# A change to a kernel

A Trainium2 kernel in raw Bass. Each change is traced through the code before it is run; then its result is given, and at the end why.

## The inputs

From the reference program:

~~~python
kernel_name = 'mk_gnn_resnorm_d1_gnn_r8_99b27d'
_drawn_inputs = setup_inputs
def setup_inputs(seed: int=0):
    np.random.seed(seed)
    _w = jnp.asarray
    def _rec_inputs():
        import jax
        import jax.numpy as jnp
        _gk = jax.random.key(seed)
        x = -0.0003713 + 1 * jax.random.normal(jax.random.fold_in(_gk, 1), (6250, 128), jnp.float32)
        _s = jax.random.randint(jax.random.fold_in(_gk, 2), (100000,), 0, 6250, jnp.int32)
        _d = jax.random.randint(jax.random.fold_in(_gk, 3), (100000,), 0, 6250, jnp.int32)
        _loop = jnp.arange(6250, dtype=jnp.int32)
        src = jnp.concatenate([_s, _d, _loop])
        dst = jnp.concatenate([_d, _s, _loop])
        _o = jnp.argsort(dst, stable=True)
        src = src[_o]
        dst = dst[_o]
        edge_attr_128 = 5.93493e-05 + 1.00006 * jax.random.normal(jax.random.fold_in(_gk, 11), (206250, 128), jnp.float32)
        return (x, src, dst, edge_attr_128)
    x, src, dst, edge_attr_128 = _rec_inputs()
    def _L0_gnn_setup():
        import jax, jax.numpy as jnp
        import numpy as np
        N_NODES = 12500
        N_EDGES = 75000
        HIDDEN = 128
        key = jax.random.key(seed)
        ks = jax.random.split(key, 12)
        s = 0.05
        x = jax.random.normal(ks[0], (N_NODES, HIDDEN), dtype=jnp.float32)
        edge_index = jax.random.randint(ks[1], (2, N_EDGES), 0, N_NODES, dtype=jnp.int64)
        edge_features = jax.random.normal(ks[2], (N_EDGES, HIDDEN), dtype=jnp.float32)
        global_feat = jax.random.normal(ks[3], (1, HIDDEN), dtype=jnp.float32)
        W_c = jax.random.normal(ks[4], (3 * HIDDEN, HIDDEN), dtype=jnp.float32) * s
        b_c = jnp.zeros((HIDDEN,), dtype=jnp.float32)
        W1 = jax.random.normal(ks[5], (HIDDEN, HIDDEN), dtype=jnp.float32) * s
        b1 = jnp.zeros((HIDDEN,), dtype=jnp.float32)
        W2 = jax.random.normal(ks[6], (HIDDEN, HIDDEN), dtype=jnp.float32) * s
        b2 = jnp.zeros((HIDDEN,), dtype=jnp.float32)
        W3 = jax.random.normal(ks[7], (HIDDEN, HIDDEN), dtype=jnp.float32) * s
        b3 = jnp.zeros((HIDDEN,), dtype=jnp.float32)
        return {'x': x, 'edge_index': edge_index, 'edge_features': edge_features, 'global_feat': global_feat, 'W_c': W_c, 'b_c': b_c, 'W1': W1, 'b1': b1, 'W2': W2, 'b2': b2, 'W3': W3, 'b3': b3}
    _L0_gnn_all = _L0_gnn_setup()
    _L0_gnn_in = {k: v for k, v in _L0_gnn_all.items() if k in ('global_feat', 'W_c', 'b_c', 'W1', 'b1', 'W2', 'b2', 'W3', 'b3')}
    del _L0_gnn_all
    return {'x': x, 'src': src, 'dst': dst, 'edge_attr_128': edge_attr_128, 'L0_gnn_global_feat': _L0_gnn_in['global_feat'], 'L0_gnn_W_c': _L0_gnn_in['W_c'], 'L0_gnn_b_c': _L0_gnn_in['b_c'], 'L0_gnn_W1': _L0_gnn_in['W1'], 'L0_gnn_b1': _L0_gnn_in['b1'], 'L0_gnn_W2': _L0_gnn_in['W2'], 'L0_gnn_b2': _L0_gnn_in['b2'], 'L0_gnn_W3': _L0_gnn_in['W3'], 'L0_gnn_b3': _L0_gnn_in['b3']}
def setup_inputs(seed=0):
    import zlib
    import numpy as np
    out = dict(_drawn_inputs(seed))
    spreads = {'L0_gnn_b_c': (0.0, 0.8),
     'L0_gnn_b1': (0.0, 0.8),
     'L0_gnn_b2': (0.0, 0.303),
     'L0_gnn_b3': (0.0, 0.1)}
    factors = {}
    for name, (base, spread) in spreads.items():
        noise = np.random.default_rng([zlib.crc32(name.encode()), seed]).standard_normal(out[name].shape)
        drawn = base * np.exp(spread * noise) if base else spread * noise
        out[name] = jnp.asarray(drawn.astype(out[name].dtype))
    for name, factor in factors.items():
        out[name] = (out[name] * factor).astype(out[name].dtype)
    return out
~~~

## The kernel

This version passes the check below. Parts that the changes do not touch are left out, as marked.

~~~python
import concourse.bass as bass
from concourse import mybir
from contextlib import ExitStack
def gnn_bucketed_edge_sum_mlp_layernorm(nc, x, xT, src, feats, glob, W_c, b_c, W1, b1, W2, b2, W3, b3, out):
    fp32, f16, i32 = mybir.dt.float32, mybir.dt.float16, mybir.dt.int32
    ALU = mybir.AluOpType
    ACT = mybir.ActivationFunctionType
    AX = mybir.AxisListType
    P = 128
    N, D = x.shape
    E = src.shape[0]
    TP = 128
    COLS = E // TP
    REST = E - COLS * TP
    TILES = COLS + 1
    ROWS = 3
    TPB = 2
    NBAT = TILES // TPB
    SLOTS = 120
    K = -(-N // P)
    KS = K + 1
    ROWF = D + 1
    BLK = ROWS * ROWF
    CB = 4
    XS = 4
    BODY = CB * XS
# ... lines 27 to 33 stand in the diff
    TURNS = JB // STREAMS
    HALF = JB // 2
    GAP = ROWS
# ... lines 37 to 43 stand in the diff
    TSHIFT = 9
    assert TROWS == 1 << TSHIFT
    STEPS = -(-((E + K * (STREAMS * GAP + TROWS - 1)) // TROWS) // MS) * MS
    SURE = -(-(E + K * STREAMS * GAP) // TROWS)
    MOST = (E + K * (STREAMS * GAP + TROWS - 1)) // TROWS
    SPARE = 512
    SPT = 12
    SPARES = -(-(MOST - SURE) // SPT)
# ... lines 52 to 54 left out
    ENDS = -(-KS // AT_ONCE)
    FILLS = SPARES + ENDS
    END_GAP = GAP - 1 + PIECE
    assert FILLS <= BODIES and PIECES % 32 == 0
    FAR = (SPT * SPARES + 1) * TROWS
    JUNK = (MOST + 2) * TROWS + FAR + STREAMS * SPARE
    DROWS = JUNK + P * PIECE
    UNIT = 3
    RUNITS = ROWF // UNIT
# ... lines 64 to 71 left out
    buckets = nc.dram_tensor("buckets", (DROWS, ROWF), fp32, kind="Internal").ap()
    units = buckets.rearrange("r (u w) -> (r u) w", w=UNIT)
# ... lines 74 to 76 left out
    with ctx:
        def sb(name, shape, dt=fp32):
            return ctx.enter_context(nc.sbuf_tensor(name, shape, dt))
        def sem(name):
            return ctx.enter_context(nc.semaphore(name))
# ... lines 82 to 88 left out
        block_no = sb("block_no", [P, P], f16)
# ... lines 90 to 102 left out
        arena_words = max(2 * TILES + TILES // 2 + XS * CB * TPB * ROWF + 4 * TPB * ROWS * SLOTS + STREAMS * BLK + 5 * JB + STEPS,
# ... lines 104 to 110 left out
        ids_i = carve(TILES, i32)
        local1 = carve(TILES)
        key16 = carve(TILES // 2, f16)
        feat = carve(XS * CB * TPB * ROWF).rearrange("p (s t f) -> p s t f", s=XS, f=ROWF)
        perm = carve(4 * TPB * ROWS * SLOTS).rearrange("p (s t n) -> p s t n", s=4, t=TPB)
        rows = carve(STREAMS * BLK).rearrange("p (s n) -> p s n", s=STREAMS)
        border = carve(JB)
        count_f = carve(JB)
        incl_f = carve(JB)
        tmp_f = carve(JB)
        whole16 = carve(JB // 2, f16)
        pair16 = carve(HALF // 2, f16)
# ... lines 123 to 133 stand in the diff
        small = sb("small", [P, 12])
        small_i = sb("small_i", [P, 2], i32)
        small16 = sb("small16", [P, 1], f16)
        gap_at = sb("gap_at", [P, STREAMS], i32)
# ... lines 138 to 140 left out
        fill_at = sb("fill_at", [P, FILLS])
        fill_now = sb("fill_now", [P, 1], i32)
        window = sb("window", [1, STEPS], i32)
        slot_f = sb("slot_f", [P, 2, CB * TPB])
        picked = sb("picked", [P, CB * TPB, K])
        reach = sb("reach", [P, RS, P], f16)
        index = sb("index", [P, XS, CB], i32)
# ... lines 148 to 191 left out
        ps = ctx.enter_context(nc.psum_tensor("ps", [P, 8, 512], fp32))
        CNT, BOFF, RISE, SMALL, PAIRS, WINDOW = 0, 2, 0, 6, 7, 3
        MOVED, RANK, GOTO = 0, 4, 6
# ... lines 195 to 225 left out
        places_made = sem("places_made")
# ... lines 227 to 242 left out
        feats_loaded = [sem(f"feats_loaded{s}") for s in range(XS)]
# ... lines 244 to 251 left out
        rows_ready = sem("rows_ready")
        reach_made = sem("reach_made")
        reach_used = sem("reach_used")
        index_ready = sem("index_ready")
# ... lines 256 to 262 stand in the diff
        apart_made = sem("apart_made")
        last_marked = sem("last_marked")
        summed = sem("summed")
        evicted = sem("evicted")
# ... lines 267 to 304 left out
        exp_done = [sem(f"exp{n}_done") for n in (1, 2)]
        log_done = [sem(f"log{n}_done") for n in (1, 2)]
        hidden = [sem(f"hidden{n}_ready") for n in (1, 2)]
        def wait(eng, s, value):
# ... lines 309 to 317 stand in the diff
            return min(CB, NBAT - c * CB)
        block = ctx.enter_context(nc.Block())
        @block.sync
        def _(sp):
            sp.dma_start(ids_i[0:TP, 0:COLS], src_v).then_inc(ids_loaded, 16)
            sp.wait_ge(pads_set, 1)
            sp.dma_start(ids_i[0:REST, COLS:TILES], src[COLS * TP:E].rearrange("(p t) -> p t", t=1))\
              .then_inc(ids_loaded, 16)
            def load(c, s):
                n = CB * TPB * ROWF
                sp.dma_start(feat[0:TP, s, :, :].rearrange("p t f -> p (t f)"), feats_v[:, bass.ds(c * n, n)])\
                  .then_inc(feats_loaded[s], 16)
            for s in range(XS):
                load(s, s)
            sp.wait_ge(zeros_set, 1)
# ... lines 333 to 340 stand in the diff
            for s in range(XS):
                reload(1, s)
            with sp.Fori(2, BODIES) as i:
# ... lines 344 to 349 stand in the diff
            s, n = c % XS, (NBAT - c * CB) * TPB - 1
            sp.dma_start(feat[0:REST, s, n, :], feats[COLS * TP:E, :]).then_inc(rest_loaded, 16)
# ... lines 352 to 359 stand in the diff
                             buckets[bass.ds(s * TROWS, TROWS), :].rearrange("(p r) f -> p (r f)", r=QR))\
                  .then_inc(members_loaded[m], 16)
            for m in range(MS):
                load_members(m, m)
            for c, (t0, nt) in enumerate(chunks):
                with sp.Fori(1 + c * TURN_X, 1 + (c + 1) * TURN_X if c < NCH - 1 else STEPS // MS) as i:
                    for m in range(MS):
                        sp.wait_ge(summed, i * MS + (m + 1 - MS))
                        load_members(i * MS + m, m)
                sp.dma_start(xt[:, t0 * NP_:(t0 + nt) * NP_], xT[:, t0 * NP_:(t0 + nt) * NP_])\
                  .then_inc(xt_loaded, 16)
            for c, (t0, nt) in enumerate(chunks):
                if c < NCH - 1:
                    sp.wait_ge(normed, t0 + nt)
                else:
                    sp.wait_ge(last_normed, nt)
                for a, b in ((0, 112), (112, NP_)):
                    sp.dma_start(out_v[a:b, t0:t0 + nt, :],
                                 xn[a:b, t0 * D:(t0 + nt) * D].rearrange("p (t f) -> p t f", f=D))\
                      .then_inc(out_sent, 16)
            sp.wait_ge(out_sent, 32 * NCH)
        @block.gpsimd
        def _(pool):
# ... lines 383 to 388 left out
            pool.memset(gap_rows[:, :], float(GAP)).then_inc(consts_set, 1)
            pool.memset(far_rows[:, :], -0.5 * ROWS).then_inc(consts_set, 1)
# ... lines 391 to 413 left out
            pool.memset(count_f[:, :], 0.0).then_inc(ones_set, 1)
# ... lines 415 to 420 left out
            for o in range(STREAMS):
                pool.indirect_dma_start(
                    units, bass.IndirectOffsetOnAxis(ap=gap_at[0:K, o:o + 1], axis=0),
                    zero_src[0:K, 0:(GAP if o < STREAMS - 1 else END_GAP) * ROWF], None).then_inc(scattered[o], 16)
            pool.wait_ge(last_zeroed, 16)
            def fill(i, n):
                pool.wait_ge(fill_taken, i + 1)
                if not isinstance(i, int):
                    pool.nop(nofuse=True)
                pool.indirect_dma_start(
                    units, bass.IndirectOffsetOnAxis(ap=fill_now[:, :], axis=0),
                    zero_src[:, 0:n * ROWF], None).then_inc(filled, 16)
            def scatter(i, k):
                s, b = k // CB % XS, k % CB
                o = k % STREAMS
# ... lines 436 to 461 stand in the diff
                scatter_body(i)
                fill(i, SPT * QR)
# ... lines 464 to 473 stand in the diff
                into = sums[:, bass.ds(first, P)]
                pool.wait_ge(evicted, s + 1)
                wait(pool, added, s)
                pool.nop(nofuse=True)
                pool.tensor_tensor(into, into, staged[:, m % 4, :], ALU.add).then_inc(added, 1)
            for m in range(MS):
                add_sums(m, m)
            with pool.Fori(1, STEPS // MS) as i:
                for m in range(MS):
                    add_sums(i * MS + m, m)
            def rstd(c):
# ... lines 485 to 489 left out
                pool.tensor_tensor(sq, r0, r0, ALU.mult).then_inc(newt_a, 1)
                pool.wait_ge(newt_a, c + 1)
                pool.tensor_tensor(br, sq, v, ALU.mult).then_inc(newt_b, 1)
                pool.wait_ge(newt_b, c + 1)
                pool.tensor_scalar(sq, br, -0.5, 1.5, ALU.mult, ALU.add).then_inc(newt_c, 1)
                pool.wait_ge(newt_c, c + 1)
                pool.tensor_tensor(r, sq, r0, ALU.mult).then_inc(rstd_ready, 1)
                pool.wait_ge(rstd_ready, c + 1)
                pool.wait_ge(mean_ready, c + 1)
                pool.tensor_tensor(br, less_mean[0:NP_, s, 0:nt], r, ALU.mult).then_inc(shift_ready, 1)
            def normalise(c):
                t0, nt = chunks[c]
                pool.wait_ge(shift_ready, c + 1)
                for t in range(nt):
                    part = xn[:, (t0 + t) * D:(t0 + t + 1) * D]
                    pool.tensor_scalar(part, part, newt[0:NP_, c % 2, 2, t:t + 1], newt[0:NP_, c % 2, 1, t:t + 1],
                                       ALU.mult, ALU.add).then_inc(normed, 1)
# ... lines 507 to 511 left out
        def _(dve):
# ... lines 513 to 516 left out
            for h in range(2):
# ... lines 518 to 521 left out
                dve.tensor_copy(key16[0:TP, a:b], local1.bitcast(i32)[0:TP, a:b]).then_inc(keys_made, 1)
            def masks():
# ... lines 524 to 530 left out
                dve.tensor_scalar(ident128_16[0:K, :], eye[0:K, 0:K], float(P), None, ALU.mult).then_inc(tables16_set, 1)
                for at_ in (0, ODD):
                    dve.tensor_copy(before16[:, at_:at_ + KS], tri[:, 0:KS]).then_inc(tables16_set, 1)
                    dve.memset(before16[:, at_ + KS:at_ + KS + 1], float(P)).then_inc(tables16_set, 1)
                    dve.tensor_tensor(differ[:, at_:at_ + KS + 1], eye[:, 0:KS + 1], ident[:, 0:KS + 1], ALU.subtract)\
                       .then_inc(tables16_set, 1)
            def mark_bucket(k):
                wait(dve, hot_counted, k - 2)
                dve.tensor_scalar(of_bucket[0:TP, k % 3, :], key16[0:TP, :], float(k), None, ALU.is_equal)\
                   .then_inc(hot_counts_made, 1)
            def hot(c, s):
                n = TPB * (CB if not isinstance(c, int) else chunk_batches(c))
                wait(dve, slot_made, c - 1)
                dve.tensor_tensor(hotc[0:TP, s % 2, :, :, :].rearrange("p b t k -> p (b t) k")[:, 0:n, :],
                                  keys_k[0:TP, :].unsqueeze(1).to_broadcast([TP, n, K]),
                                  key16[0:TP, bass.ds(c * (CB * TPB), n)].unsqueeze(2).to_broadcast([TP, n, K]),
                                  ALU.is_equal).then_inc(hot_made, 1)
            def slots(i, s):
                c = i * XS + s
                n = TPB * (CB if not isinstance(i, int) else chunk_batches(c))
                dve.wait_ge(ranked, c + 1)
                wait(dve, slot_made, c)
                dve.tensor_tensor(picked[0:TP, 0:n, :],
                                  hotc[0:TP, s % 2, :, :, :].rearrange("p b t k -> p (b t) k")[:, 0:n, :],
                                  ps[0:TP, RANK + s % 2, 0:n * K].rearrange("p (t k) -> p t k", k=K), ALU.mult)\
# ... lines 556 to 563 stand in the diff
                mark_bucket(k)
                if k == K // 3:
                    masks()
                if k == K // 2:
                    dve.tensor_scalar(local1[0:TP, :], key16[0:TP, :], float(-P), 1.0, ALU.mult, ALU.add).then_inc(local_a, 1)
                if k == K // 2 + 6:
                    dve.wait_ge(local_a, 1)
                    dve.tensor_tensor(local1[0:TP, :], local1[0:TP, :], ids_i[0:TP, :], ALU.add).then_inc(local_a, 1)
# ... lines 572 to 579 left out
            dve.tensor_copy(count_f[0:K, 0:HALF], ps[0:K, CNT, 0:HALF]).then_inc(counts_a, 1)
            dve.wait_ge(counts_a, 1)
            dve.wait_ge(counts_b, 1)
            dve.tensor_scalar(whole16[0:K, :], count_f[0:K, :], 1.0 / ROWS, 1024.0 + 1.0 / ROWS, ALU.mult, ALU.add)\
               .then_inc(thirds_a, 1)
            dve.wait_ge(thirds_a, 1)
            dve.tensor_scalar(whole16[0:K, :], whole16[0:K, :], -1024.0, None, ALU.add).then_inc(whole_made, 1)
            dve.wait_ge(masks_set, 4)
            ends = count_f[0:KS, JB - STREAMS:JB]
            dve.tensor_scalar(ends, ends, gap_rows[0:KS, :], None, ALU.add).then_inc(gaps_added, 1)
            dve.wait_ge(gaps_added, 1)
            by_list, incl_by_list = (a[0:KS, :].rearrange("p (c s) -> p s c", s=STREAMS) for a in (count_f, incl_f))
            for o in range(STREAMS):
                wait(dve, scanned, o)
                dve.tensor_tensor_scan(incl_by_list[:, o, :], tmp_f[0:KS, 0:TURNS], by_list[:, o, :],
                                       0.0 if o == 0 else incl_by_list[:, o - 1, TURNS - 1:TURNS],
                                       ALU.mult, ALU.add).then_inc(scanned, 1)
            dve.wait_ge(scanned, STREAMS)
# ... lines 598 to 606 left out
            dve.tensor_scalar(small[0:KS, 1:2], ps[0:KS, SMALL, 0:1], float(TROWS), far_rows[0:KS, :], ALU.mult, ALU.add)\
               .then_inc(base_made, 1)
            dve.tensor_scalar(small[0:KS, 2:3], ps[0:KS, SMALL, 0:1], float(TROWS), float(-GAP), ALU.mult, ALU.add)\
               .then_inc(base_made, 1)
            dve.wait_ge(base_made, 2)
            dve.tensor_scalar(gap_at[0:K, :], incl_f[0:K, JB - STREAMS:JB], small[0:K, 2:3], float(RUNITS),
                              ALU.add, ALU.mult).then_inc(gap_at_made, 1)
            dve.wait_ge(base_made, 2)
            dve.scalar_tensor_tensor(tmp_f[0:KS, :], incl_f[0:KS, :], small[0:KS, 1:2], count_f[0:KS, :],
                                     ALU.add, ALU.subtract).then_inc(places_a, 1)
            dve.wait_ge(iota_set, 9)
            dve.wait_ge(places_a, 1)
# ... lines 619 to 624 stand in the diff
            dve.tensor_tensor(small[0:KS, 4:5], small[0:KS, 2:3], incl_f[0:KS, JB - 1:JB], ALU.add).then_inc(base_a, 1)
            dve.wait_ge(base_a, 4)
            eye = ident[0:KS, 1:KS + 1]
            dve.tensor_scalar(diagonal[0:KS, 0, :], eye, small[0:KS, 3:4], float(TROWS), ALU.mult, ALU.mult)\
               .then_inc(diagonal_made, 1)
            dve.tensor_scalar(diagonal[0:KS, 1, :], eye, small[0:KS, 4:5], None, ALU.mult).then_inc(diagonal_made, 1)
            slots(0, 0)
            for h, part in enumerate(halves(goto16)):
                rise = ps[:, RISE + h, 0:HALF]
                dve.wait_ge(rise_done, h + 1)
                dve.tensor_scalar(part, rise, 0.125, None, ALU.mult).then_inc(goto_a, 1)
# ... lines 636 to 650 stand in the diff
                                  ALU.add, ALU.mult).then_inc(fill_at_made, 1)
                for q in range(AT_ONCE):
                    rows_ = slice(q * PIECES, (q + 1) * PIECES)
                    dve.tensor_scalar(end_f[rows_, 0, 0:KS], tile_ends[rows_, 0, :], back_no[rows_, :],
                                      float(q * PIECES * PIECE), ALU.add, ALU.add).then_inc(end_a, 1)
                dve.memset(end_f[:, 0, KS:ENDS * AT_ONCE], 0.0).then_inc(end_b, 1)
                dve.wait_ge(end_a, AT_ONCE)
                dve.scalar_tensor_tensor(end_f[:, 1, 0:KS], tile_ends[:, 1, :], float(GAP - 1), end_f[:, 0, 0:KS],
                                         ALU.add, ALU.is_le).then_inc(end_b, 1)
# ... lines 660 to 662 left out
                dve.tensor_tensor(end_f[:, 0, 0:KS], end_f[:, 0, 0:KS], end_f[:, 1, 0:KS], ALU.mult).then_inc(end_c, 1)
                dve.wait_ge(end_c, 1)
                for q in range(AT_ONCE):
                    rows_ = slice(q * PIECES, (q + 1) * PIECES)
                    dve.tensor_scalar(fill_at[rows_, SPARES:FILLS],
                                      end_f[rows_, 0, :].rearrange("p (j q) -> p j q", q=AT_ONCE)[:, :, q],
                                      junk_no[rows_, :], float(RUNITS), ALU.add, ALU.mult).then_inc(fill_at_made, 1)
            def permutation(i, k):
                c, s, b = i * XS + k // CB, k // CB % 2, k % CB
# ... lines 672 to 680 stand in the diff
                for t in range(TPB):
                    dve.tensor_scalar(perm[0:TP, b, t, :], slot_no[0:TP, :, :].rearrange("p r b -> p (r b)"),
                                      slot_f[0:TP, s, b * TPB + t:b * TPB + t + 1], None, ALU.is_equal)\
# ... lines 684 to 690 stand in the diff
            def place(i, k):
                last = isinstance(i, int)
                s, b = k // CB, k % CB
                c = i * XS + s
                if b == 0 and (not last or c + 2 < CHUNKS):
                    hot(c + 2, s + 2)
                if b == 2 and (not last or c + 1 < CHUNKS):
                    slots(i, s + 1)
                if not last or k + 2 < NBAT:
                    permutation(i, k + 2)
            def place_body(i):
                for k in range(BODY):
                    place(i, k)
            for g in range(BODY):
                place(0, g)
                if g == 1:
                    dve.wait_ge(window_done, 1)
                    dve.tensor_scalar(window[:, :], ps[0:1, WINDOW, 0:STEPS], -1.0, float(P), ALU.add, ALU.mult)\
# ... lines 709 to 714 left out
            def mark_nodes(s, m, turn):
                dve.wait_ge(members_loaded[m], turn * 16 + 16)
                wait(dve, summed, s - 3)
                for r in range(QR - 1):
                    last = dve.tensor_scalar(mark[:, m % 4, r, :], node_no[:, :],
                                             members[:, m, r * ROWF + D:(r + 1) * ROWF], None, ALU.is_equal)
                last.then_inc(marked, 1)
            def add_b3(t):
                part = xn[:, bass.ds(t * D, D)]
                dve.tensor_tensor(part, part, b3all[0:NP_, :], ALU.add).then_inc(xb_ready, 1)
# ... lines 725 to 735 left out
            def softplus(layer, c):
# ... lines 737 to 740 left out
                dve.scalar_tensor_tensor(act_h[:, layer, c % 2, 0:n], ps[:, (LIN1, LIN2)[layer] + c % 2, 0:n],
                                         (less_1, less_2)[layer][:, :], act_a[:, layer, c % 2, 0:n],
                                         ALU.max, ALU.add).then_inc(hidden[layer], 1)
            def residual(c):
                t0, nt = chunks[c]
                part = xn[:, t0 * D:(t0 + nt) * D]
# ... lines 747 to 749 left out
                dve.tensor_tensor(part, part, ps[0:NP_, LIN3 + c % 2, 0:nt * D], ALU.add).then_inc(resid_done, 1)
            def statistics(c):
# ... lines 752 to 756 left out
                wait(dve, shift_ready, c - 1)
# ... lines 758 to 777 left out
            dve.tensor_tensor(sq, r0, r0, ALU.mult).then_inc(last_a, 1)
            dve.wait_ge(last_a, 1)
            dve.tensor_tensor(br, sq, v, ALU.mult).then_inc(last_a, 1)
            dve.wait_ge(last_a, 2)
            dve.tensor_scalar(sq, br, -0.5, 1.5, ALU.mult, ALU.add).then_inc(last_a, 1)
            dve.wait_ge(last_a, 3)
            dve.tensor_tensor(r, sq, r0, ALU.mult).then_inc(last_a, 1)
            dve.wait_ge(last_a, 4)
            dve.wait_ge(mean_ready, NCH)
            dve.tensor_tensor(br, less_mean[0:NP_, s, 0:nt], r, ALU.mult).then_inc(last_a, 1)
            dve.wait_ge(last_a, 5)
            for t in range(nt):
                part = xn[:, (t0 + t) * D:(t0 + t + 1) * D]
                dve.tensor_scalar(part, part, last_newt[0:NP_, 2, t:t + 1], last_newt[0:NP_, 1, t:t + 1],
                                  ALU.mult, ALU.add).then_inc(last_normed, 1)
        @block.scalar
        def _(act):
# ... lines 795 to 805 left out
            act.activation(sums[:, :], zero_col[:, :].to_broadcast([P, KS * P]), ACT.Copy).then_inc(zeros_set, 1)
            act.wait_ge(hot_counted, K)
            act.wait_ge(ones_set, 9)
            act.activation(count_f[0:K, HALF:NBAT], ps[0:K, CNT + 1, 0:NBAT - HALF], ACT.Copy).then_inc(counts_b, 1)
            for h, part in enumerate(halves(border)):
                act.wait_ge(boff_done, h + 1)
                act.activation(part[:, :], ps[:, BOFF + h, 0:HALF], ACT.Copy, scale=-1.0, bias=0.5).then_inc(border_made, 1)
# ... lines 813 to 838 stand in the diff
            def set_locals(i, s):
                c = i * XS + s
                act.wait_ge(feats_loaded[s % XS], (i + s // XS) * 16 + 16)
                if isinstance(i, int) and c == CHUNKS - 1:
                    act.wait_ge(rest_loaded, 16)
                n = (CB if not isinstance(i, int) else chunk_batches(c)) * TPB
                if not isinstance(i, int):
                    act.nop(nofuse=True)
                act.activation(feat[0:TP, s % XS, 0:n, D], local1[0:TP, bass.ds(c * (CB * TPB), n)], ACT.Copy)\
                   .then_inc(locals_set, 1)
# ... lines 849 to 859 stand in the diff
                wait(act, filled, i * 16)
                if not isinstance(i, int):
                    act.nop(nofuse=True)
                act.activation(fill_now[:, :], fill_at[:, bass.ds(i, 1)], ACT.Copy).then_inc(fill_taken, 1)
            act.wait_ge(local_a, 2)
# ... lines 865 to 872 stand in the diff
                c = i * XS + s
# ... lines 874 to 884 stand in the diff
            take_fill(0)
            with act.Fori(1, FILLS) as i:
                for k in range(BODY):
                    take(i, k)
                    if k == 2 * CB:
                        take_fill(i)
            with act.Fori(FILLS, BODIES - 1) as i:
                for k in range(BODY):
                    take(i, k)
            for g in range((BODIES - 1) * BODY, NBAT):
# ... lines 895 to 898 left out
            act.activation(const_c[:, :], ps[:, 6, 0:1], ACT.Identity, bias=col_bc[:, :]).then_inc(const_c_ready, 1)
# ... lines 900 to 902 left out
            act.activation(const_1[:, :], ps[:, 6, 1:2], ACT.Identity, bias=col_b1[:, :]).then_inc(const_1_ready, 1)
            act.wait_ge(const_2_done, 1)
            act.activation(const_2[:, :], ps[:, 6, 2:3], ACT.Identity, bias=col_b2[:, :]).then_inc(const_2_ready, 1)
# ... lines 906 to 911 left out
            def log1p_exp(layer, c):
# ... lines 913 to 915 left out
                wait(act, hidden[layer], c - 1)
                z = ps[:, (LIN1, LIN2)[layer] + c % 2, 0:n]
                bias = (const_1, const_2)[layer]
                act.activation(a, z, ACT.Abs, bias=bias[:, :]).then_inc(abs_done[layer], 1)
# ... lines 920 to 922 left out
                act.activation(a, a, ACT.Ln, bias=1.0).then_inc(log_done[layer], 1)
            def guess_rstd(c):
# ... lines 925 to 928 left out
                wait(act, shift_ready, c - 1)
                act.activation(guess[0:NP_, c % 2, 0:nt], logv[0:NP_, c % 2, 0:nt], ACT.Exp, scale=-0.5)\
                   .then_inc(guess_ready, 1)
            def evict_sums(s, m):
                act.wait_ge(summed, s + 1)
                wait(act, added, s - 3)
                act.activation(staged[:, m % 4, :], ps[:, m, 0:P], ACT.Copy).then_inc(evicted, 1)
            def last_apart(s, m, turn):
                act.wait_ge(members_loaded[m], turn * 16 + 16)
                wait(act, last_marked, s - 1)
                act.activation(apart[:, m % 2, :], node_no[:, :], ACT.Abs, scale=-1.0,
                               bias=members[:, m, QR * ROWF - 1:QR * ROWF]).then_inc(apart_made, 1)
            def last_mark(s, m):
                act.wait_ge(apart_made, s + 1)
                wait(act, summed, s - 3)
# ... lines 944 to 972 left out
        def _(pe):
# ... lines 974 to 987 left out
            for h, part in enumerate(halves(whole16)):
                pe.matmul(ps[:, BOFF + h, 0:HALF], before16[0:K, :], part[0:K, :], start=True, stop=True)\
                  .then_inc(boff_done, 1)
            for odd in range(2):
                at_ = (1 - odd) * ODD
                mm = pe.matmul(ps[:, PAIRS, 0:HALF], tri_at16[0:K, at_:at_ + P],
# ... lines 994 to 998 left out
            def rank(i, s):
                c, s, i = i * XS + s, s % XS, i + s // XS
                nb = CB if not isinstance(c, int) else chunk_batches(c)
                n = nb * TPB * K
                pe.wait_ge(hot_made, c + 1)
                wait(pe, slot_made, c - 1)
                out_ = ps[0:TP, RANK + s % 2, 0:n].rearrange("p (b t k) -> p b t k", b=nb, t=TPB)
                hot_ = hotc[0:TP, s % 2, 0:nb, :, :]
                pe.matmul(ps[0:TP, RANK + s % 2, 0:n], tri16[0:TP, 0:TP], hot_.rearrange("p b t k -> p (b t k)"),
                          start=True, stop=False)
# ... lines 1009 to 1019 stand in the diff
                                   ident2_16[:, :, :].unsqueeze(2).to_broadcast([P, 2, TPB, K]), start=False,
                                   stop=(b + 2 == nb))
# ... lines 1022 to 1032 stand in the diff
            def move(i, k):
                c, s, b = i * XS + k // CB, k // CB % XS, k % CB
                if b == 0:
                    pe.wait_ge(feats_loaded[s], (i + k // CB // XS) * 16 + 16)
                    pe.wait_ge(locals_set, c + 1)
                    if isinstance(i, int) and c == CHUNKS - 1:
                        pe.wait_ge(rest_loaded, 16)
                wait(pe, rows_ready, packed(i, k - 3))
                pe.wait_ge(perm_made, packed(i, k + 1) * TPB)
                for r in range(ROWS):
                    for t in range(TPB):
                        mm = pe.matmul(ps[0:SLOTS, MOVED + b, r * ROWF:(r + 1) * ROWF],
                                       perm[0:TP, b, t, r * SLOTS:(r + 1) * SLOTS], feat[0:TP, s, b * TPB + t, :],
                                       start=(t == 0), stop=(t == TPB - 1))
                mm.then_inc(moved, 1)
            def goto(i, k):
# ... lines 1049 to 1068 stand in the diff
                    pe.wait_ge(window_made, 1)
                work(0, g)
                if g == 0:
                    pe.wait_ge(starts_made, 1)
                    pe.wait_ge(border_made, 2)
                    pe.matmul(ps[0:1, WINDOW, 0:STEPS], ones16[0:KS, 0:1], starts16[0:KS, :], start=True, stop=True)\
                      .then_inc(window_done, 1)
            with pe.Fori(1, BODIES - 1) as i:
                for k in range(BODY):
                    work(i, k)
            for g in range((BODIES - 1) * BODY, NBAT):
# ... lines 1080 to 1084 left out
            for part in range(2):
                mm = pe.matmul(ps[:, 4, part * D:(part + 1) * D], wc[:, part, :], eye, start=True, stop=True)
# ... lines 1087 to 1102 left out
            def sum_members(s, m):
                pe.wait_ge(marked, s + 1)
                pe.wait_ge(last_marked, s + 1)
                wait(pe, evicted, s + 1 - MS)
# ... lines 1107 to 1115 left out
            def linear1(c):
                t0, nt = chunks[c]
                out1 = ps[:, LIN1 + c % 2, 0:nt * NP_]
                wait(pe, hidden[0], c - 1)
# ... lines 1120 to 1127 left out
            def linear2(c):
                n = chunks[c][1] * NP_
                pe.wait_ge(hidden[0], c + 1)
                wait(pe, hidden[1], c - 1)
                pe.matmul(ps[:, LIN2 + c % 2, 0:n], w2[:, :], act_h[:, 0, c % 2, 0:n], start=True, stop=True)\
                  .then_inc(lin_done[1], 1)
            def linear3(c):
                pe.wait_ge(hidden[1], c + 1)
                wait(pe, resid_done, c - 1)
# ... lines 1137 to 1167 left out
~~~

## The check

Each version is built for the chip and then run in the instruction-level simulator with its race detector on. The run must end, and the outputs must be finite and agree with the reference within bounds. A version can fail by a data race, a semaphore race, a deadlock, NaN or inf, wrong values, a read of memory that it has not written, or a refusal by the build. The simulator fills memory that was never written with NaN and refuses most reads of bytes that still belong to an earlier tile.

## Change 1, to the kernel above

~~~diff
--- before.py
+++ after.py
@@ -27,7 +27,9 @@
     RS = 8
     AHEAD = RS + 3
     BODIES = (NBAT - 1) // BODY
-    DIRECTS = BODIES - 1
+    PERIOD = 8
+    ND = BODY // PERIOD
+    DIRECTS = NBAT // PERIOD
     CHUNKS = -(-NBAT // CB)
     STREAMS = 2 * CB
     JB = -(-NBAT // STREAMS) * STREAMS
@@ -37,7 +39,7 @@
     ODD = 64
     assert NBAT * TPB == TILES and NBAT - HALF <= HALF <= 512
     assert (TP * TPB + K * (ROWS - 1)) // ROWS <= SLOTS <= P and ROWS * ROWF <= 512
-    assert ROWS == 3
+    assert ROWS == 3 and PERIOD % CB == 0 and BODY % PERIOD == 0
     MS = 8
     QR = 4
     TROWS = QR * P
@@ -123,11 +125,11 @@
         starts16 = carve(-(-STEPS // 2), f16)[:, 0:STEPS]
         assert at[0] <= arena_words + 64
         goto16 = sb("goto16", [P, JB], f16)
-        first_i = sb("first_i", [P, BODIES], i32)
-        first_hi = sb("first_hi", [P, BODIES], f16)
-        first_lo = sb("first_lo", [P, BODIES], f16)
+        first_i = sb("first_i", [P, DIRECTS], i32)
+        first_hi = sb("first_hi", [P, DIRECTS], f16)
+        first_lo = sb("first_lo", [P, DIRECTS], f16)
         ident128_16 = sb("ident128_16", [P, K], f16)
-        direct_at = sb("direct_at", [P, TPB], i32)
+        direct_at = sb("direct_at", [P, ND, TPB], i32)
         hotc = sb("hotc", [P, 2, CB, TPB, K], f16)
         of_bucket = sb("of_bucket", [P, 3, TILES], f16)
         to_bucket = sb("to_bucket", [P, 2 * K - 1], f16)
@@ -256,7 +258,7 @@
         firsts_a = sem("firsts_a")
         firsts_made = sem("firsts_made")
         direct_ready = sem("direct_ready")
-        direct_landed = sem("direct_landed")
+        direct_landed = [sem(f"direct_landed{d}") for d in range(ND)]
         scattered = [sem(f"scattered{o}") for o in range(STREAMS)]
         members_loaded = [sem(f"members_loaded{s}") for s in range(MS)]
         marked = sem("marked")
@@ -309,9 +311,13 @@
             if not isinstance(value, int) or value > 0:
                 eng.wait_ge(s, value)
         def packed(i, k):
-            return i * (BODY - 1) + (k - min(k // BODY, DIRECTS))
+            return i * (BODY - ND) + (k - k // PERIOD)
         def is_direct(k):
-            return k % BODY == BODY - 1 and k < DIRECTS * BODY
+            return k % PERIOD == PERIOD - 1
+        def directs(i, k):
+            return i * ND + k // PERIOD
+        def ends_direct(s):
+            return (s + 1) * CB % PERIOD == 0
         def halves(a):
             return [a[:, h * HALF:(h + 1) * HALF] for h in range(2)]
         def chunk_batches(c):
@@ -333,8 +339,8 @@
             sp.dma_start(buckets[MOST * TROWS:STEPS * TROWS, :].rearrange("(p r) f -> p (r f)", p=P),
                          zero_src[:, 0:(STEPS - MOST) * QR * ROWF]).then_inc(last_zeroed, 16)
             def reload(i, s):
-                if s == XS - 1:
-                    sp.wait_ge(direct_landed, i * (16 * TPB))
+                if ends_direct(s):
+                    sp.wait_ge(direct_landed[s * CB // PERIOD], i * (16 * TPB))
                 else:
                     sp.wait_ge(moved, packed(i, (s + 1 - XS) * CB))
                 load(i * XS + s, s)
@@ -344,6 +350,8 @@
                 for s in range(XS):
                     reload(i, s)
             for c in range(BODIES * XS, CHUNKS):
+                if ends_direct(c):
+                    sp.wait_ge(direct_landed[c % XS * CB // PERIOD], c // XS * (16 * TPB))
                 sp.wait_ge(moved, packed(0, (c + 1 - XS) * CB))
                 if c < CHUNKS - 1:
                     load(c, c % XS)
@@ -352,8 +360,9 @@
             sp.dma_start(feat[0:TP, s, 0:n, :].rearrange("p t f -> p (t f)"), feats_v[:, (COLS - n) * ROWF:COLS * ROWF])\
               .then_inc(feats_loaded[s], 16)
             for o in range(STREAMS):
-                sp.wait_ge(scattered[o], (len(range(o, NBAT, STREAMS)) - (DIRECTS if o == STREAMS - 1 else 0)) * 16 + 16)
-            sp.wait_ge(direct_landed, DIRECTS * 16 * TPB)
+                sp.wait_ge(scattered[o], (0 if is_direct(o) else len(range(o, NBAT, STREAMS))) * 16 + 16)
+            for d in range(ND):
+                sp.wait_ge(direct_landed[d], len(range(d, DIRECTS, ND)) * 16 * TPB)
             sp.wait_ge(filled, 16 * FILLS)
             def load_members(s, m):
                 sp.dma_start(members[:, m, :],
@@ -436,26 +445,28 @@
                 if b == 0:
                     pool.wait_ge(index_ready, i * XS + (k // CB + 1))
                 pool.wait_ge(rows_ready, packed(i, k + 1))
-                if isinstance(i, int) and k < STREAMS:
+                if isinstance(i, int) and i == 0 and k < STREAMS:
                     pool.wait_ge(scattered[o], 16)
                 if not isinstance(i, int):
                     pool.nop(nofuse=True)
                 pool.indirect_dma_start(
                     units, bass.IndirectOffsetOnAxis(ap=index[0:SLOTS, s, b:b + 1], axis=0),
                     rows[0:SLOTS, o, :], None).then_inc(scattered[o], 16)
-            def scatter_direct(i):
-                pool.wait_ge(direct_ready, i + 1)
-                pool.wait_ge(scattered[STREAMS - 1], i * 16 + 32)
+            def scatter_direct(i, k):
+                d = k // PERIOD % ND
+                pool.wait_ge(direct_ready, directs(i, k) + 1)
                 if not isinstance(i, int):
                     pool.nop(nofuse=True)
                 for t in range(TPB):
                     pool.indirect_dma_start(
-                        units, bass.IndirectOffsetOnAxis(ap=direct_at[0:TP, t:t + 1], axis=0),
-                        feat[0:TP, XS - 1, (CB - 1) * TPB + t, :], None).then_inc(direct_landed, 16)
-            def scatter_body(i):
-                for k in range(BODY - 1):
-                    scatter(i, k)
-                scatter_direct(i)
+                        units, bass.IndirectOffsetOnAxis(ap=direct_at[0:TP, d, t:t + 1], axis=0),
+                        feat[0:TP, k // CB % XS, (CB - 1) * TPB + t, :], None).then_inc(direct_landed[d], 16)
+            def scatter_body(i, n=BODY):
+                for k in range(n):
+                    if is_direct(k):
+                        scatter_direct(i, k)
+                    else:
+                        scatter(i, k)
             scatter_body(0)
             fill(0, SPT * QR)
             with pool.Fori(1, SPARES) as i:
@@ -464,10 +475,9 @@
             with pool.Fori(SPARES, FILLS) as i:
                 scatter_body(i)
                 fill(i, PIECE)
-            with pool.Fori(FILLS, DIRECTS) as i:
+            with pool.Fori(FILLS, BODIES) as i:
                 scatter_body(i)
-            for g in range(DIRECTS * BODY, NBAT):
-                scatter(0, g)
+            scatter_body(BODIES, NBAT - BODIES * BODY)
             pool.wait_ge(window_made, 1)
             def add_sums(s, m):
                 first = pool.value_load(window[0:1, bass.ds(s, 1)], min_val=0, max_val=(KS - 1) * P)
@@ -556,8 +566,8 @@
                    .then_inc(picked_made, 1)
                 dve.wait_ge(picked_made, c + 1)
                 wait(dve, perm_made, packed(i, (s - 1) * CB) * TPB)
-                if s % XS == 1:
-                    wait(dve, direct_ready, i if not isinstance(i, int) else min((c - 1) // XS, DIRECTS))
+                if ends_direct(s - 2):
+                    wait(dve, direct_ready, directs(i, (s - 1) * CB))
                 dve.tensor_reduce(slot_f[0:TP, s % 2, 0:n], picked[0:TP, 0:n, :], AX.X, ALU.add).then_inc(slot_made, 1)
             dve.wait_ge(keys_made, 2)
             for k in range(K):
@@ -619,6 +629,16 @@
             dve.wait_ge(border_made, 2)
             dve.scalar_tensor_tensor(count_f[0:KS, :], border[0:KS, :], float(ROWS), tmp_f[0:KS, :],
                                      ALU.mult, ALU.add).then_inc(places_made, 1)
+            def firsts():
+                dve.wait_ge(places_made, 1)
+                at_ = count_f[0:K, 0:DIRECTS * PERIOD].rearrange("p (i k) -> p i k", k=PERIOD)[:, :, PERIOD - 1]
+                dve.tensor_scalar(first_i[0:K, :], at_, 1.0 / P, None, ALU.mult).then_inc(firsts_a, 1)
+                dve.wait_ge(firsts_a, 1)
+                dve.tensor_copy(first_hi[0:K, :], first_i[0:K, :]).then_inc(firsts_made, 1)
+                dve.tensor_scalar(first_i[0:K, :], first_i[0:K, :], float(-P), -1.0, ALU.mult, ALU.add).then_inc(firsts_a, 1)
+                dve.wait_ge(firsts_a, 2)
+                dve.tensor_tensor(first_lo[0:K, :], first_i[0:K, :], at_, ALU.add).then_inc(firsts_made, 1)
+            firsts()
             dve.tensor_copy(small[0:KS, 5:6], small_i[0:KS, 0:1]).then_inc(base_a, 1)
             dve.wait_ge(base_a, 2)
             dve.tensor_tensor(small[0:KS, 3:4], small[0:KS, 0:1], small[0:KS, 5:6], ALU.add).then_inc(base_a, 1)
@@ -636,15 +656,6 @@
                 dve.wait_ge(goto_a, 2 * h + 1)
                 dve.scalar_tensor_tensor(part[ODD:P, :], rise[ODD:P, :], 0.125, part[ODD:P, :], ALU.mult, ALU.subtract)\
                    .then_inc(goto_a, 1)
-            def firsts():
-                dve.wait_ge(places_made, 1)
-                at_ = count_f[0:K, 0:BODIES * BODY].rearrange("p (i k) -> p i k", k=BODY)[:, :, BODY - 1]
-                dve.tensor_scalar(first_i[0:K, :], at_, 1.0 / P, None, ALU.mult).then_inc(firsts_a, 1)
-                dve.wait_ge(firsts_a, 1)
-                dve.tensor_copy(first_hi[0:K, :], first_i[0:K, :]).then_inc(firsts_made, 1)
-                dve.tensor_scalar(first_i[0:K, :], first_i[0:K, :], float(-P), -1.0, ALU.mult, ALU.add).then_inc(firsts_a, 1)
-                dve.wait_ge(firsts_a, 2)
-                dve.tensor_tensor(first_lo[0:K, :], first_i[0:K, :], at_, ALU.add).then_inc(firsts_made, 1)
             def zero_writes():
                 dve.wait_ge(ends_copied, 1)
                 dve.tensor_scalar(fill_at[:, 0:SPARES], spare_no[:, :], tile_ends[:, 0, K - 1:K], float(RUNITS),
@@ -672,9 +683,9 @@
                 if b == 0:
                     dve.wait_ge(slot_made, c + 1)
                 if is_direct(k):
-                    turn = i + k // BODY
-                    wait(dve, direct_landed, turn * (16 * TPB))
-                    dve.tensor_scalar(direct_at[0:TP, :], slot_f[0:TP, s, b * TPB:(b + 1) * TPB], float(RUNITS), None,
+                    d, turn = k // PERIOD % ND, i + k // BODY
+                    wait(dve, direct_landed[d], turn * (16 * TPB))
+                    dve.tensor_scalar(direct_at[0:TP, d, :], slot_f[0:TP, s, b * TPB:(b + 1) * TPB], float(RUNITS), None,
                                       ALU.mult).then_inc(direct_ready, 1)
                     return
                 wait(dve, moved, packed(i, k - 3))
@@ -684,7 +695,6 @@
                        .then_inc(perm_made, 1)
             permutation(0, 0)
             permutation(0, 1)
-            firsts()
             dve.wait_ge(base_a, 1)
             dve.tensor_scalar(starts16[0:KS, :], tile_no[0:KS, :], small[0:KS, 0:1], None, ALU.is_ge)\
                .then_inc(starts_made, 1)
@@ -813,26 +823,29 @@
             act.wait_ge(boff_done, 3)
             act.activation(pair16[:, :], ps[:, PAIRS, 0:HALF], ACT.Identity, scale=float(ROWS), bias=1.0)\
                .then_inc(boff1_made, 1)
-            def reached(g, r):
-                wait(act, reach_used, g + 1 - RS)
-                if not isinstance(g, int):
+            def reached(i, k):
+                if is_direct(k):
+                    return
+                wait(act, reach_used, packed(i, k - RS) + 1)
+                if not isinstance(i, int):
                     act.nop(nofuse=True)
-                act.activation(reach[:, r, 0:SLOTS], block_no[:, 0:SLOTS], ACT.Sign, bias=border[:, bass.ds(g, 1)])\
-                   .then_inc(reach_made, 1)
-            def indices(c, s, turn, body):
-                n = CB if not isinstance(c, int) else chunk_batches(c)
-                act.wait_ge(reach_used, c * CB + n)
+                act.activation(reach[:, k % RS, 0:SLOTS], block_no[:, 0:SLOTS], ACT.Sign,
+                               bias=border[:, bass.ds(i * BODY + k, 1)]).then_inc(reach_made, 1)
+            def indices(i, s):
+                c, s, i, turn = i * XS + s, s % XS, i + s // XS, i * (XS // 2) + s // 2
+                n = CB - 1 if ends_direct(s) else CB
+                if isinstance(c, int):
+                    n = min(n, chunk_batches(c))
+                act.wait_ge(reach_used, packed(i, s * CB + n))
                 if not isinstance(c, int) or c >= XS:
-                    for b in range(CB - s % 2):
+                    for b in range(n):
                         act.wait_ge(scattered[s % 2 * CB + b], turn * 16)
-                    if s == 1:
-                        act.wait_ge(scattered[STREAMS - 1], 16 + body * 16)
                 act.activation(index[0:SLOTS, s, 0:n], ps[0:SLOTS, GOTO + s % 2, 0:n], ACT.Identity,
                                scale=4.0 * RUNITS, bias=part_row[0:SLOTS, :]).then_inc(index_ready, 1)
             act.wait_ge(border_made, 2)
             act.wait_ge(iota_set, 9)
             for g in range(RS):
-                reached(g, g % RS)
+                reached(0, g)
             act.wait_ge(ends_done, 1)
             act.activation(tile_ends[:, :, :].rearrange("p a k -> p (a k)"), ps[:, SMALL, 8:8 + 2 * KS], ACT.Copy)\
                .then_inc(ends_copied, 1)
@@ -849,11 +862,7 @@
             def take_rows(i, k):
                 o, turn = k % STREAMS, i * (BODY // STREAMS) + k // STREAMS
                 act.wait_ge(moved, packed(i, k + 1))
-                if o == STREAMS - 1:
-                    body = i + k // BODY
-                    wait(act, direct_landed, body * (16 * TPB))
-                    wait(act, scattered[o], body * 16 + (32 if k % BODY == BODY - 1 else 16))
-                elif not isinstance(i, int) or turn:
+                if not isinstance(i, int) or turn:
                     act.wait_ge(scattered[o], turn * 16 + 16)
                 act.activation(rows[0:SLOTS, o, :], ps[0:SLOTS, MOVED + k % CB, 0:BLK], ACT.Copy).then_inc(rows_ready, 1)
             def take_fill(i):
@@ -865,8 +874,8 @@
             for c in range(XS - 2):
                 set_locals(0, c)
             for g in range(RS, AHEAD):
-                reached(g, g % RS)
-            indices(0, 0, 0, 0)
+                reached(0, g)
+            indices(0, 0)
             def take(i, k):
                 ends = isinstance(i, int)
                 s, b = k // CB, k % CB
@@ -874,11 +883,11 @@
                 if b == CB - 1 and (not ends or c + XS - 2 < CHUNKS):
                     set_locals(i, s + (XS - 2))
                 if b == 1 and (not ends or c + 1 < CHUNKS):
-                    indices(c + 1, (s + 1) % XS, i * (XS // 2) + (s + 1) // 2, i + (s + 1) // XS)
+                    indices(i, s + 1)
                 if not is_direct(k):
                     take_rows(i, k)
                 if not ends or k + AHEAD < NBAT:
-                    reached(i * BODY + (k + AHEAD), (k + AHEAD) % RS)
+                    reached(i, k + AHEAD)
             for k in range(BODY):
                 take(0, k)
             act.wait_ge(fill_at_made, 1 + AT_ONCE)
@@ -1009,11 +1018,11 @@
                 for t in range(1, TPB):
                     for before in range(t):
                         pe.matmul(out_[:, :, t, :], ones16[0:TP, 0:TP], hot_[:, :, before, :], start=False, stop=False)
-                if s == XS - 1 and not (isinstance(i, int) and i >= DIRECTS):
-                    body = i
+                if ends_direct(s) and nb == CB:
+                    first = directs(i, s * CB)
                     pe.wait_ge(firsts_made, 2)
                     for part, table in ((first_hi, ident128_16[0:K, :]), (first_lo, ident2_16[0:K, 0, :])):
-                        pe.matmul(out_[:, CB - 1, :, :], part[0:K, bass.ds(body, 1)].to_broadcast([K, TP]),
+                        pe.matmul(out_[:, CB - 1, :, :], part[0:K, bass.ds(first, 1)].to_broadcast([K, TP]),
                                   table.unsqueeze(1).to_broadcast([K, TPB, K]), start=False, stop=False)
                 for b in range(0, nb, 2):
                     mm = pe.matmul(out_[:, b:b + 2, :, :], pair16[:, bass.ds(c * (CB // 2) + b // 2, 1)].to_broadcast([P, TP]),
@@ -1022,11 +1031,11 @@
                 mm.then_inc(ranked, 1)
             pe.wait_ge(boff1_made, 1)
             rank(0, 0)
-            rank(0, 1)
             pe.wait_ge(places_made, 1)
             for h, part in enumerate(halves(count_f)):
                 pe.matmul(ps[:, RISE + h, 0:HALF], differ[0:KS, :], part[0:KS, :], start=True, stop=True)\
                   .then_inc(rise_done, 1)
+            rank(0, 1)
             pe.wait_ge(diagonal_made, 2)
             pe.matmul(ps[:, SMALL, 8:8 + 2 * KS], ones32[0:KS, :], diagonal[0:KS, :, :].rearrange("p a k -> p (a k)"),
                       start=True, stop=True).then_inc(ends_done, 1)
@@ -1049,20 +1058,21 @@
                 c, s, b = i * XS + k // CB, k // CB % 2, k % CB
                 if b == 0:
                     wait(pe, index_ready, c - 1)
-                pe.wait_ge(reach_made, i * BODY + (k + 1))
+                pe.wait_ge(reach_made, packed(i, k + 1))
                 pe.matmul(ps[0:SLOTS, GOTO + s, b:b + 1], reach[:, k % RS, 0:SLOTS],
                           goto16[:, bass.ds(i * BODY + k, 1)], start=True, stop=True).then_inc(reach_used, 1)
             pe.wait_ge(ends_copied, 1)
             pe.wait_ge(goto_a, 4)
             for k in range(RS):
-                goto(0, k)
+                if not is_direct(k):
+                    goto(0, k)
             def work(i, k):
                 last = isinstance(i, int)
                 if k % CB == 1 and (not last or k // CB + 2 < CHUNKS):
                     rank(i, k // CB + 2)
                 if not is_direct(k):
                     move(i, k)
-                if not last or k + RS < NBAT:
+                if not is_direct(k + RS) and (not last or k + RS < NBAT):
                     goto(i, k + RS)
             for g in range(BODY):
                 if g == 3:
~~~

### Trace

1. Hunks in order.
- Constants: PERIOD=8, ND=2, DIRECTS=NBAT//8; new assert.
- `first_i/hi/lo` widen to DIRECTS; `direct_at` becomes [P,ND,TPB].
- `direct_landed` becomes two semaphores.
- `packed`, `is_direct`, `directs`, `ends_direct` are redefined or new.
- SP: `reload`, tail loads, final waits on `scattered`/`direct_landed`.
- Pool: `scatter`'s first-turn wait, `scatter_direct` (its wait on `scattered[STREAMS - 1]` goes), `scatter_body`, loop bounds.
- DVE: `slots` wait, `firsts` moved earlier, `permutation`'s direct arm.
- ACT: `reached`, `indices`, `take_rows` (its stream-7 arm goes), callers.
- PE: `rank` first-place matmuls, `rank(0, 1)` after RISE, `goto` skipped for direct batches.

2. Numbers. E=206250 gives COLS=1611, REST=42, TILES=1612, NBAT=806, K=49, KS=50, BODIES=50, CHUNKS=202, STREAMS=8, JB=808, HALF=404. DIRECTS=100, up from 49. Direct batches are 7, 15, ..., 799: every batch of stream 7. Batches 800..805 are all packed. Growth in SBUF is 200+100+100+8=408 bytes per partition, plus one semaphore; the totals cannot be formed from the printed lines.

3. `packed(i,k)=14i+k-k//8` should count packed batches before 16i+k. packed(0,7)=7, packed(0,8)=7, packed(0,16)=14, packed(1,-3)=14-3+1=12, which is batches 0..12 less batch 7. Correct, negative offsets included.

4. SP reuse of `feat`. reload(1,1) waits `direct_landed[0]>=32`. Are the moves of batches 4..6 covered too? Pool issues batch 7's DMAs after waiting `rows_ready` for batch 6, which follows `moved`; covered. reload(1,0) waits moved>=packed(1,-12)=4, reload(1,2) moved>=11. Tail c=201: `direct_landed[0]>=50*32`, direct batch 791 in chunk 197. Final: 50*32 on each d. `scattered[0]` needs 101*16+16, `scattered[6]` 100*16+16, `scattered[7]` 16. All counts are reachable and full.

5. Can two turns mix on one `direct_landed[d]`? A turn adds 32 through two DMAs, and every wait is a multiple of 32. The next turn's DMAs wait `direct_ready`, and DVE signals that only after `wait(dve, direct_landed[d], turn * (16 * TPB))`. No mixing, and `direct_at` is not overwritten early. Operand `direct_at[0:TP, d, t:t + 1]` is one int32 per partition, written by the DVE line of the same d.

6. Does the direct DMA see the local ids in column D? Pool has already waited for batch k-1's row, moved by PE after `pe.wait_ge(locals_set, c + 1)` for that same chunk. Ordered.

7. `slot_f` reuse: s=3, i=0 waits directs(0,8)=1, the direct batch of chunk 1. For s=1, i>=1: directs(i,0)=2i, the direct batch of the previous body's chunk 3. These permutations stand earlier on DVE. No cycle.

8. `firsts` follows the increment of `places_made` and reads count_f columns 7, 15, ..., 799. Places stay below about 454*512, so place/128 is at most about 1816, exact in f16. rank(0,1) waits firsts_made>=2, produced by DVE before any wait on ranked. Rank bank 5 differs from RISE banks 0 and 1. rank s=1 uses column 2i and s=3 column 2i+1; chunk 201 has nb=2 and skips. This closes.

9. `reached`/`goto`. Batch 8 waits reach_used>=packed(0,0)+1=1, the goto of batch 0 in the same reach slot. goto(0,k) waits reach_made>=packed(0,k+1). `indices(0,1)` waits reach_used>=packed(0,7)=7 and reads three GOTO columns, so the skipped column is not read. Chunk 201: n=min(3,2)=2. Index reuse for chunk 4 waits scattered[0..3]>=32: zeros plus batch 0..3. `take_rows` for batch 8 waits scattered[0]>=32. These agree. PE makes batch 4s+7's goto in work 4s-1, before ACT's `indices` at 4s+1 needs it; its reach comes from take 4s-4. No deadlock.

10. `scatter_body(BODIES, 6)` passes int i=50; `i == 0` keeps the first-turn wait out of it. rows_ready reaches 50*14+6=706, which matches 806-100.

11. What did the removed stream-7 waits protect? Packed batches write three-row blocks and can spill into the next batch of their stream; direct batches write exact rows, so with stream 7 wholly direct there is no spill to order. However, `scattered[7]` also carries the zero write of `END_GAP * ROWF` from `gap_at`. Before, batch 7's `pool.wait_ge(scattered[o], 16)` was met in body 0, ahead of every fill. Now o=7 never enters `scatter`. The only printed wait on `scattered[7]` is SP's last one.

12. Does that zero write meet another write? Its start is incl_f[last]-GAP+base, the end of the bucket's data. Call that e; it covers [e, e+GAP-1+PIECE) = [e, e+2+PIECE). The fills from `PIECE` use `end_f`, keeping a piece start S when `tile_ends[:, 1, :] + (GAP-1) <= S`, and `small[...,4:5]` gives tile_ends[1]=e. Assuming pieces step by PIECE (`back_no` is filled in a line left out), the first kept S lies in [e+2, e+2+PIECE), below the zero write's end. So for each bucket with such a piece the two DMAs write at least one common row of `buckets`.

13. Are they ordered? SPARES=ceil((454-406)/12)=4, so those fills start in body 4. Pool reaches them through `fill_taken`; ACT's `take_fill` waits `filled` and, in the printed lines, nothing of stream 7. ACT's `indices` now waits only streams 4..6 on odd chunks, and `take_rows` skips direct batches. `pool.wait_ge(last_zeroed, 16)` concerns another DMA. No printed edge leads from the stream-7 zero write to the fills through a wait on `scattered[7]`. The DMA page of the Trainium skill says a strongly ordered increment follows earlier writes of its engine, which may make the bytes land safely in practice. It also says the ordering an author has is the completion semaphore, and that the same queue is no substitute.

14. Would values suffer? Both DMAs write zeros, so the result is the same in either order. Only a detector that goes by addresses and waits sees it. The per-stream junk areas (`STREAMS * SPARE`) suggest that indirect destinations are kept apart by address, though how the detector treats two DMAs of one queue is not printed.

15. Weighing: packed counts, rank, goto, feat reuse and the two landing semaphores all close. The one fault found is a write-write pair on `buckets`: the stream-7 zero write of the gap against the end fills, with no wait on `scattered[7]` between them after the removal of the early waits on it. A data race is forecast; a pass remains possible if an omitted line or the detector's queue model orders the pair.

Verdict before the run: it fails with a data race (chance of passing: 36 in 100).

### Result

The version passed the check.

## Why change 1 passed

A near version deadlocked:

~~~text
DeadlockException: Deadlock detected!
simulate(): machine quiescent with 38 timeline(s) still parked — deadlock:
  core 0 I-1678: parked on SemWait { wait: SyncWait { sync_type: semaphore, id: 162, ant_name: Some("index_ready"), wait_mode: sem_ge_imm, wait_value: Some(1), wait_reg: None }, receive_overhead_ns: 8 }
  core 0 I-2947: parked on SemWait { wait: SyncWait { sync_type: semaphore, id: 131, ant_name: Some("rise_done"), wait_mode: sem_ge_imm, wait_value: Some(1), wait_reg: None }, receive_overhead_ns: 7 }
[cut]
~~~

From that version to this one:

~~~diff
--- before.py
+++ after.py
@@ -630,4 +630,14 @@
             dve.scalar_tensor_tensor(count_f[0:KS, :], border[0:KS, :], float(ROWS), tmp_f[0:KS, :],
                                      ALU.mult, ALU.add).then_inc(places_made, 1)
+            def firsts():
+                dve.wait_ge(places_made, 1)
+                at_ = count_f[0:K, 0:DIRECTS * PERIOD].rearrange("p (i k) -> p i k", k=PERIOD)[:, :, PERIOD - 1]
+                dve.tensor_scalar(first_i[0:K, :], at_, 1.0 / P, None, ALU.mult).then_inc(firsts_a, 1)
+                dve.wait_ge(firsts_a, 1)
+                dve.tensor_copy(first_hi[0:K, :], first_i[0:K, :]).then_inc(firsts_made, 1)
+                dve.tensor_scalar(first_i[0:K, :], first_i[0:K, :], float(-P), -1.0, ALU.mult, ALU.add).then_inc(firsts_a, 1)
+                dve.wait_ge(firsts_a, 2)
+                dve.tensor_tensor(first_lo[0:K, :], first_i[0:K, :], at_, ALU.add).then_inc(firsts_made, 1)
+            firsts()
             dve.tensor_copy(small[0:KS, 5:6], small_i[0:KS, 0:1]).then_inc(base_a, 1)
             dve.wait_ge(base_a, 2)
@@ -647,13 +657,4 @@
                 dve.scalar_tensor_tensor(part[ODD:P, :], rise[ODD:P, :], 0.125, part[ODD:P, :], ALU.mult, ALU.subtract)\
                    .then_inc(goto_a, 1)
-            def firsts():
-                dve.wait_ge(places_made, 1)
-                at_ = count_f[0:K, 0:DIRECTS * PERIOD].rearrange("p (i k) -> p i k", k=PERIOD)[:, :, PERIOD - 1]
-                dve.tensor_scalar(first_i[0:K, :], at_, 1.0 / P, None, ALU.mult).then_inc(firsts_a, 1)
-                dve.wait_ge(firsts_a, 1)
-                dve.tensor_copy(first_hi[0:K, :], first_i[0:K, :]).then_inc(firsts_made, 1)
-                dve.tensor_scalar(first_i[0:K, :], first_i[0:K, :], float(-P), -1.0, ALU.mult, ALU.add).then_inc(firsts_a, 1)
-                dve.wait_ge(firsts_a, 2)
-                dve.tensor_tensor(first_lo[0:K, :], first_i[0:K, :], at_, ALU.add).then_inc(firsts_made, 1)
             def zero_writes():
                 dve.wait_ge(ends_copied, 1)
@@ -695,5 +696,4 @@
             permutation(0, 0)
             permutation(0, 1)
-            firsts()
             dve.wait_ge(base_a, 1)
             dve.tensor_scalar(starts16[0:KS, :], tile_no[0:KS, :], small[0:KS, 0:1], None, ALU.is_ge)\
@@ -1032,9 +1032,9 @@
             pe.wait_ge(boff1_made, 1)
             rank(0, 0)
-            rank(0, 1)
             pe.wait_ge(places_made, 1)
             for h, part in enumerate(halves(count_f)):
                 pe.matmul(ps[:, RISE + h, 0:HALF], differ[0:KS, :], part[0:KS, :], start=True, stop=True)\
                   .then_inc(rise_done, 1)
+            rank(0, 1)
             pe.wait_ge(diagonal_made, 2)
             pe.matmul(ps[:, SMALL, 8:8 + 2 * KS], ones32[0:KS, :], diagonal[0:KS, :, :].rearrange("p a k -> p (a k)"),
~~~

The change could most easily have broken in the start-up order between PE and DVE. `ends_direct(1)` is now true, so `rank(0, 1)` holds `pe.wait_ge(firsts_made, 2)`, and PE issues everything behind that wait later.

In the near version `rank(0, 1)` stood ahead of the matmuls that increment `rise_done`, while `firsts()` stood on DVE after the loop with `dve.wait_ge(rise_done, h + 1)`. PE needed `firsts_made` from DVE, and DVE needed `rise_done` from PE. The message shows one timeline parked on `rise_done` at 1, which fits DVE's `dve.wait_ge(rise_done, h + 1)`. The timeline parked on `index_ready` at 1 is likely downstream: `goto` never runs, so `indices(0, 0)` never finishes. PE's wait on `firsts_made` is not among the lines shown; by the code it would be in the cut part.

Here both sides are moved. `firsts()` follows the `places_made` increment, and `rank(0, 1)` follows the RISE matmuls. Either move alone would open this cycle: `firsts()` needs only `places_made`, and the RISE matmuls need the same. That is by the code; neither single move was run. In the kernel before the change only `s == XS - 1` waited on `firsts_made`, and that rank is issued later, from `work`.

The trace in hindsight. The forecast in step 15 was wrong; the waits that steps 11 and 13 read from the printed lines are as they say. The trace took "No printed edge leads from the stream-7 zero write to the fills" as a race, though the address overlap itself rested on assumed spacing of `back_no`. Step 14 already noted that the detector's treatment of two DMAs on one queue is not printed, yet step 15 forecast a data race. The run reported no race. Whether the rows overlap, and whether something orders them, the evidence does not settle. The Trainium skill's DMA page says the same queue is no substitute for the completion semaphore, so the pass does not clear this for the chip. In the kernel before the change, batch 7's `pool.wait_ge(scattered[o], 16)` ordered the two; in the passing version stream 7 no longer reaches that wait.

Step 8 closed the real risk rightly: `firsts_made` comes "before any wait on ranked". It did not name the `rise_done` cycle that both moves avoid.

To carry over. When a widened condition puts a wait into an earlier call, list what that engine issues behind it and check that the signalling engine needs none of that first.
